# Value projection spread over two warm-up steps, a second PSUM bank for the closing output tiles, and a shorter tail for the last LayerNorm tile

A Trainium2 kernel in raw Bass, reviewed for correctness before it was run.

## The reference

~~~python
import numpy as np
import jax
import jax.numpy as jnp
def _softmax(x, axis=-1):
    return jax.nn.softmax(x, axis=axis)
def _gelu(x):
    return jax.nn.gelu(x, approximate=True)
def _silu(x):
    return jax.nn.silu(x)
def _sigmoid(x):
    return jax.nn.sigmoid(x)
def _layernorm(x, axis=-1, eps=1e-05):
    m = jnp.mean(x, axis=axis, keepdims=True)
    v = jnp.var(x, axis=axis, keepdims=True)
    return (x - m) / jnp.sqrt(v + eps)
def _scatter_add(tgt, idx, src, axis=0):
    return tgt.at[idx].add(src)
def _segment_sum(src, seg, n):
    return jax.ops.segment_sum(src, seg, n)
kernel_name = 'mk_xattn_seq_d1_seqx_r2_13e2b8'
def setup_inputs(seed: int=0):
    np.random.seed(seed)
    _w = jnp.asarray
    def _rec_inputs():
        import jax
        import jax.numpy as jnp
        _rk = jax.random.key(seed)
        x = -0.0002928 + 1 * jax.random.normal(jax.random.fold_in(_rk, 1), (8, 1024, 512), jnp.float32)
        _lenS = 1024 - jax.random.randint(jax.random.fold_in(_rk, 7), (8,), 0, max(1, 1024 // 4) + 1, jnp.int32)
        _lenS2 = 64 - jax.random.randint(jax.random.fold_in(_rk, 8), (8,), 0, max(1, 64 // 4) + 1, jnp.int32)
        _ctx_1024P = jax.random.normal(jax.random.fold_in(_rk, 11), (8, 16, 512), jnp.float32)
        _ctx_1024c = jax.random.dirichlet(jax.random.fold_in(_rk, 511), 0.3 * jnp.ones((16,), jnp.float32), (8, 64))
        _ctx_1024t = jnp.einsum('bsk,bkd->bsd', _ctx_1024c, _ctx_1024P)
        _ctx_1024t = _ctx_1024t * jax.lax.rsqrt(jnp.mean(jnp.square(_ctx_1024t)) + 1e-12) * 0.953939
        ctx_1024 = -1.39393e-06 + 0.999914 * (_ctx_1024t + 0.3 * jax.random.normal(jax.random.fold_in(_rk, 611), (8, 64, 512), jnp.float32))
        return (x, ctx_1024)
    x, ctx_1024 = _rec_inputs()
    def _L0_xattn_setup():
        import jax, jax.numpy as jnp
        import numpy as np
        D_MODEL = 512
        NUM_HEADS = 16
        D_K = D_MODEL // NUM_HEADS
        LN_EPS = 1e-05
        key = jax.random.key(seed)
        ks = jax.random.split(key, 9)
        B, S = (2, 1024)
        scale = 1.0 / np.sqrt(D_MODEL)
        return {'query': jax.random.normal(ks[0], (B, S, D_MODEL), jnp.float32), 'key': jax.random.normal(ks[1], (B, S, D_MODEL), jnp.float32), 'value': jax.random.normal(ks[2], (B, S, D_MODEL), jnp.float32), 'w_q': jax.random.normal(ks[3], (D_MODEL, D_MODEL), jnp.float32) * scale, 'w_k': jax.random.normal(ks[4], (D_MODEL, D_MODEL), jnp.float32) * scale, 'w_v': jax.random.normal(ks[5], (D_MODEL, D_MODEL), jnp.float32) * scale, 'w_o': jax.random.normal(ks[6], (D_MODEL, D_MODEL), jnp.float32) * scale, 'b_o': jnp.zeros((D_MODEL,), jnp.float32), 'ln_gamma': jnp.ones((D_MODEL,), jnp.float32), 'ln_beta': jnp.zeros((D_MODEL,), jnp.float32)}
    _L0_xattn_all = _L0_xattn_setup()
    _L0_xattn_in = {k: v for k, v in _L0_xattn_all.items() if k in ('w_q', 'w_k', 'w_v', 'w_o', 'b_o', 'ln_gamma', 'ln_beta')}
    del _L0_xattn_all
    return {'x': x, 'ctx_1024': ctx_1024, 'L0_xattn_w_q': _L0_xattn_in['w_q'], 'L0_xattn_w_k': _L0_xattn_in['w_k'], 'L0_xattn_w_v': _L0_xattn_in['w_v'], 'L0_xattn_w_o': _L0_xattn_in['w_o'], 'L0_xattn_b_o': _L0_xattn_in['b_o'], 'L0_xattn_ln_gamma': _L0_xattn_in['ln_gamma'], 'L0_xattn_ln_beta': _L0_xattn_in['ln_beta']}
def reference(x, ctx_1024, L0_xattn_w_q, L0_xattn_w_k, L0_xattn_w_v, L0_xattn_w_o, L0_xattn_b_o, L0_xattn_ln_gamma, L0_xattn_ln_beta):
    import jax
    import jax.numpy as jnp
    def _L0_xattn_ref(query, key, value, w_q, w_k, w_v, w_o, b_o, ln_gamma, ln_beta):
        import jax, jax.numpy as jnp
        import numpy as np
        D_MODEL = 512
        NUM_HEADS = 16
        D_K = D_MODEL // NUM_HEADS
        LN_EPS = 1e-05
        B, S, _ = query.shape
        Q = (query @ w_q.T).reshape(B, S, NUM_HEADS, D_K).transpose(0, 2, 1, 3)
        K = (key @ w_k.T).reshape(B, -1, NUM_HEADS, D_K).transpose(0, 2, 1, 3)
        V = (value @ w_v.T).reshape(B, -1, NUM_HEADS, D_K).transpose(0, 2, 1, 3)
        scores = jnp.einsum('bhqd,bhkd->bhqk', Q, K) / np.sqrt(D_K)
        attn = jax.nn.softmax(scores, axis=-1)
        ctx = jnp.einsum('bhqk,bhkd->bhqd', attn, V)
        ctx = ctx.transpose(0, 2, 1, 3).reshape(B, S, D_MODEL)
        out = ctx @ w_o.T + b_o
        x = out + query
        mu = jnp.mean(x, axis=-1, keepdims=True)
        var = jnp.mean(jnp.square(x - mu), axis=-1, keepdims=True)
        return (x - mu) * jax.lax.rsqrt(var + LN_EPS) * ln_gamma + ln_beta
    x = _L0_xattn_ref(x, ctx_1024, ctx_1024, L0_xattn_w_q, L0_xattn_w_k, L0_xattn_w_v, L0_xattn_w_o, L0_xattn_b_o, L0_xattn_ln_gamma, L0_xattn_ln_beta)
    return x
_drawn_inputs = setup_inputs
def setup_inputs(seed=0):
    import zlib
    import numpy as np
    out = dict(_drawn_inputs(seed))
    spreads = {'L0_xattn_b_o': (0.0, 0.1),
     'L0_xattn_ln_gamma': (1.0, 0.2),
     'L0_xattn_ln_beta': (0.0, 0.1)}
    factors = {}
    for name, (base, spread) in spreads.items():
        noise = np.random.default_rng([zlib.crc32(name.encode()), seed]).standard_normal(out[name].shape)
        drawn = base * np.exp(spread * noise) if base else spread * noise
        out[name] = jnp.asarray(drawn.astype(out[name].dtype))
    for name, factor in factors.items():
        out[name] = (out[name] * factor).astype(out[name].dtype)
    return out
~~~

## The kernel before

This version passed the check below.

~~~python
from collections import namedtuple
from contextlib import ExitStack
import concourse.bass as bass
from concourse import mybir
Step = namedtuple("Step", "c odd batch split stage1 stage2 output next_keys next_values")
def cross_attention_kernel(nc, xT, x, ctxT, wqT, wkT, wvT, woT, b_o, gamma, beta, out):
    fp32, fp32r = mybir.dt.float32, mybir.dt.float32r
    ALU, ACT, AX = mybir.AluOpType, mybir.ActivationFunctionType, mybir.AxisListType
    P = 128
    DM, ROWS = xT.shape
    CTX_ROWS = ctxT.shape[1]
    BATCHES, HEADS = 8, 16
    KEYS = CTX_ROWS // BATCHES
    DK = DM // HEADS
    KT = DM // P
    CHUNK = 512
    CHUNKS = ROWS // CHUNK
    G = KT
    HG = HEADS // G
    PAIRS = HG // 2
    UNITS = 2
    UH = UNITS * HG
    TILES = CHUNKS * G
    SCALE = float(DK) ** -0.5
    EPS = 1e-5
    assert CHUNKS == 2 * BATCHES and G == CHUNK // P and 2 * KEYS == P and KT * P == DM
    def step_of(c, odd, batch, whole=False):
        if whole:
            return Step(c, odd, batch, True, True, True, True, not odd, odd)
        return Step(c, odd, batch, 0 <= c + 2 < CHUNKS, 0 <= c + 1 < CHUNKS, 0 <= c < CHUNKS,
                    0 <= c - 1 < CHUNKS, not odd and 0 <= batch + 1 < BATCHES, odd and 0 <= batch < BATCHES)
    def all_slots(slot):
        def quarters(eng_step, before):
            for g in range(G):
                slot(eng_step, g, before if g == 0 else eng_step, (g - 1) % G)
        return quarters
    def all_steps(eng, slot):
        quarters = all_slots(slot)
        def fixed(c):
            return step_of(c, c % 2, (c + 1) // 2)
        for c in range(-2, 3):
            quarters(fixed(c), fixed(c - 1))
        with eng.Fori(1, BATCHES - 2) as i:
            even, odd = step_of(2 * i, 0, i, whole=True), step_of(2 * i + 1, 1, i + 1, whole=True)
            quarters(odd, even)
            quarters(step_of(2 * i + 2, 0, i + 1, whole=True), odd)
        for c in range(CHUNKS - 3, CHUNKS + 1):
            quarters(fixed(c), fixed(c - 1))
        slot(fixed(CHUNKS + 1), 0, fixed(CHUNKS), G - 1)
    def wait(eng, sem, value):
        if not isinstance(value, int) or value > 0:
            eng.wait_ge(sem, value)
    xT_v = xT.rearrange("(k p) n -> k p n", p=P)
    ctxT_v, wqT_v, wkT_v, wvT_v, woT_v = (
        a.rearrange("(k p) n -> k p n", p=P) for a in (ctxT, wqT, wkT, wvT, woT))
    with ExitStack() as ctx:
        def sb(name, shape, dt, stack=ctx):
            return stack.enter_context(nc.sbuf_tensor(name, shape, dt))
        def sem(name):
            return ctx.enter_context(nc.semaphore(name))
        wq_hi, wq_lo = sb("wq_hi", [P, KT, DM], fp32r), sb("wq_lo", [P, KT, DM], fp32r)
        wo_hi, wo_lo = sb("wo_hi", [P, KT, DM], fp32r), sb("wo_lo", [P, KT, DM], fp32r)
        keys_hi, keys_lo = sb("keys_hi", [P, G, CTX_ROWS], fp32r), sb("keys_lo", [P, G, CTX_ROWS], fp32r)
        values = sb("values", [P, BATCHES, HEADS // 2, DK], fp32)
        kbd_hi, kbd_lo = sb("kbd_hi", [P, G, HG * KEYS], fp32r), sb("kbd_lo", [P, G, HG * KEYS], fp32r)
        vbd_hi, vbd_lo = sb("vbd_hi", [P, G, PAIRS * P], fp32r), sb("vbd_lo", [P, G, PAIRS * P], fp32r)
        bias_row, gamma_row, beta_row = (sb(n, [P, DM], fp32) for n in ("bias_row", "gamma_row", "beta_row"))
        ident = sb("ident", [P, P], fp32)
        minus_half = sb("minus_half", [P, 1], fp32)
        xT_raw = sb("xT_raw", [P, KT, CHUNK], fp32)
        x_hi, x_lo = sb("x_hi", [P, 2, KT, CHUNK], fp32r), sb("x_lo", [P, 2, KT, CHUNK], fp32r)
        q_hi, q_lo = sb("q_hi", [P, 2, CHUNK], fp32r), sb("q_lo", [P, 2, CHUNK], fp32r)
        shifted = sb("shifted", [P, UNITS, CHUNK], fp32)
        row_max, row_sum, row_inv = (sb(n, [P, UNITS, UH], fp32) for n in ("row_max", "row_sum", "row_inv"))
        pT_hi, pT_lo = sb("pT_hi", [P, PAIRS, CHUNK], fp32r), sb("pT_lo", [P, PAIRS, CHUNK], fp32r)
        x_raw = sb("x_raw", [P, 2, DM], fp32)
        z = sb("z", [P, 2, DM], fp32)
        y = sb("y", [P, 2, DM], fp32)
        stats = sb("stats", [P, 2, 6], fp32)
        mean_var = sb("mean_var", [P, 2, 2], fp32)
        neg_mean, var_eps, rstd, shift = (sb(n, [P, 2], fp32) for n in ("neg_mean", "var_eps", "rstd", "shift"))
        with ExitStack() as first:
            ctx_raw, wk_raw, wv_raw, wqo_raw = (
                sb(n, [P, KT, DM], fp32, first) for n in ("ctx_raw", "wk_raw", "wv_raw", "wqo_raw"))
        c_hi, c_lo = sb("c_hi", [P, 2, G, CHUNK], fp32r), sb("c_lo", [P, 2, G, CHUNK], fp32r)
        probs = sb("probs", [P, G, G, HG * KEYS], fp32)
        psum = {n: ctx.enter_context(nc.psum_tensor(n, [P, 512], fp32))
                for n in ("ps_q0", "ps_q1", "ps_s0", "ps_s1", "ps_t0", "ps_t1", "ps_c", "ps_o")}
        ps_q = [psum["ps_q0"], psum["ps_q1"]]
        ps_s = [psum["ps_s0"], psum["ps_s1"]]
        ps_t = [psum["ps_t0"], psum["ps_t1"]]
        ps_c, ps_o = psum["ps_c"], psum["ps_o"]
        ps_k = [ps_q[0], ps_q[1], ps_s[0], ps_s[1]]
        ps_v = [ps_t[0], ps_t[1], ps_c, ps_o]
        ctx_loaded, wk_loaded, wv_loaded, wq_loaded, wo_loaded = (
            [sem(f"{n}_loaded{k}") for k in range(KT)] for n in ("ctx", "wk", "wv", "wq", "wo"))
        rows_loaded = sem("rows_loaded")
        xT_loaded = [sem(f"xT_loaded{k}") for k in range(KT)]
        x_loaded = [sem(f"x_loaded{s}") for s in range(2)]
        y_stored = [sem(f"y_stored{s}") for s in range(2)]
        blocks_zeroed, ident_zeroed, ident_done = sem("blocks_zeroed"), sem("ident_zeroed"), sem("ident_done")
        keys_product, keys_hi_done, keys_lo_done = sem("keys_product"), sem("keys_hi_done"), sem("keys_lo_done")
        values_product, values_done = sem("values_product"), sem("values_done")
        wq_hi_done, wq_lo_done, wo_hi_done, wo_lo_done = (
            sem(n) for n in ("wq_hi_done", "wq_lo_done", "wo_hi_done", "wo_lo_done"))
        x_hi_done, x_lo_done = sem("x_hi_done"), sem("x_lo_done")
        q_product, q_hi_done, q_lo_done = sem("q_product"), sem("q_hi_done"), sem("q_lo_done")
        kbd_done, vbd_hi_done, vbd_lo_done = sem("kbd_done"), sem("vbd_hi_done"), sem("vbd_lo_done")
        scores_done, max_done, shifted_done, exp_done = (
            sem(n) for n in ("scores_done", "max_done", "shifted_done", "exp_done"))
        sum_done, inv_done, probs_done = sem("sum_done"), sem("inv_done"), sem("probs_done")
        pT_done, pT_hi_done, pT_lo_done = sem("pT_done"), sem("pT_hi_done"), sem("pT_lo_done")
        c_product, c_hi_done, c_lo_done = sem("c_product"), sem("c_hi_done"), sem("c_lo_done")
        o_product, biased_done, z_done = sem("o_product"), sem("biased_done"), sem("z_done")
        stats_done, mean_var_done, moments_done = sem("stats_done"), sem("mean_var_done"), sem("moments_done")
        rstd_done, shift_done, normed_done, scaled_done, y_done = (
            sem(n) for n in ("rstd_done", "shift_done", "normed_done", "scaled_done", "y_done"))
        def value_blocks(t, half, g):
            return t[64 * half:64 * half + 64, g, :].rearrange("p (x c) -> p x c", c=64)[
                :, 0:4:3, DK * half:DK * half + DK]
        block = ctx.enter_context(nc.Block())
        @block.sync
        def _(sp):
            for k in range(KT):
                sp.dma_start(ctx_raw[:, k, :], ctxT_v[k, :, :]).then_inc(ctx_loaded[k], 16)
            for k in range(KT):
                sp.dma_start(xT_raw[:, k, :], xT_v[k, :, 0:CHUNK]).then_inc(xT_loaded[k], 16)
            for k in range(KT):
                sp.dma_start(wv_raw[:, k, :], wvT_v[k, :, :]).then_inc(wv_loaded[k], 16)
            for row, src in ((bias_row, b_o), (gamma_row, gamma), (beta_row, beta)):
                sp.dma_start(row[:, :], src.partition_broadcast(P)).then_inc(rows_loaded, 16)
            for s in range(2):
                sp.dma_start(x_raw[:, s, :], x[s * P:(s + 1) * P, :]).then_inc(x_loaded[s], 16)
            for k in range(KT):
                sp.wait_ge(wq_lo_done, k + 1)
                sp.dma_start(wqo_raw[:, k, :], woT_v[k, :, :]).then_inc(wo_loaded[k], 16)
            def slot(st, g, before, gb):
                c = st.c
                tile = 4 * (c - 1) + g
                if (st.output or before.output) and (not isinstance(c, int) or tile > 1):
                    wait(sp, y_done, tile - 1)
                    sp.dma_start(out[bass.ds(P * (tile - 2), P), :], y[:, g % 2, :]).then_inc(y_stored[g % 2], 16)
                if st.output and (not isinstance(c, int) or tile + 2 < TILES):
                    wait(sp, biased_done, tile + 1)
                    sp.dma_start(x_raw[:, g % 2, :], x[bass.ds(P * (tile + 2), P), :]
                                 ).then_inc(x_loaded[g % 2], 16)
                if st.split and (not isinstance(c, int) or c + 3 < CHUNKS):
                    wait(sp, x_lo_done, 4 * (c + 2) + g + 1)
                    sp.dma_start(xT_raw[:, g, :], xT_v[g, :, bass.ds(CHUNK * (c + 3), CHUNK)]
                                 ).then_inc(xT_loaded[g], 16)
            all_steps(sp, slot)
            sp.wait_ge(y_done, TILES)
            sp.dma_start(out[P * (TILES - 1):P * TILES, :], y[:, 1, :]).then_inc(y_stored[1], 16)
            for s in range(2):
                sp.wait_ge(y_stored[s], 16 * TILES // 2)
        @block.tensor
        def _(pe):
            for g in range(G):
                for k in range(KT):
                    if g == 0:
                        pe.wait_ge(wk_loaded[k], 16)
                        pe.wait_ge(ctx_loaded[k], 16)
                    mm = nc.tensor.matmul(ps_k[g][:, :], wk_raw[:, k, g * P:(g + 1) * P], ctx_raw[:, k, :],
                                          start=(k == 0), stop=(k == KT - 1))
                mm.then_inc(keys_product, 1)
            def project_values(b2):
                for k in range(KT):
                    pe.wait_ge(wv_loaded[k], 16)
                    mm = nc.tensor.matmul(ps_v[b2][:, :], ctx_raw[:, k, b2 * P:(b2 + 1) * P], wv_raw[:, k, :],
                                          start=(k == 0), stop=(k == KT - 1))
                mm.then_inc(values_product, 1)
            def three_passes(dst, pairs):
                last = len(pairs) * 3 - 1
                n = 0
                for (l_hi, l_lo), (r_hi, r_lo) in pairs:
                    for lhs, rhs in ((l_lo, r_hi), (l_hi, r_lo), (l_hi, r_hi)):
                        mm = nc.tensor.matmul(dst, lhs, rhs, start=(n == 0), stop=(n == last))
                        n += 1
                return mm
            def slot(st, g, before, gb):
                c = st.c
                if st.stage1:
                    n = 4 * (c + 1) + g
                    par = 1 - st.odd
                    if g == 0:
                        wait(pe, x_lo_done, n + 4)
                        if isinstance(c, int) and c == -1:
                            pe.wait_ge(wq_lo_done, KT)
                    if isinstance(c, int) and c == -1:
                        pe.wait_ge(keys_lo_done, g + 1)
                    wait(pe, q_lo_done, n - 1)
                    three_passes(ps_q[g % 2][:, :], [
                        ((wq_hi[:, k, g * P:(g + 1) * P], wq_lo[:, k, g * P:(g + 1) * P]),
                         (x_hi[:, par, k, :], x_lo[:, par, k, :])) for k in range(KT)]).then_inc(q_product, 1)
                if isinstance(c, int) and c == -1:
                    project_values(g)
                if st.stage2:
                    n = 8 * c + 2 * g
                    wait(pe, probs_done, n + 2)
                    if isinstance(c, int) and c == 0 and g == 0:
                        pe.wait_ge(ident_done, 1)
                        pe.wait_ge(values_done, 4)
                    for pair in range(PAIRS):
                        wait(pe, pT_lo_done, n + pair - 1)
                        for t in range(G):
                            mm = nc.tensor.transpose(ps_t[pair][:, t * P:(t + 1) * P],
                                                     probs[:, g, t, pair * P:(pair + 1) * P], ident[:, :])
                        mm.then_inc(pT_done, 1)
                if st.output:
                    n = 4 * (c - 1) + g
                    par = 1 - st.odd
                    if g == 0:
                        wait(pe, c_lo_done, n + 4)
                        if isinstance(c, int) and c == 1:
                            pe.wait_ge(wo_lo_done, KT)
                    wait(pe, z_done, n)
                    three_passes(ps_o[:, :], [
                        ((c_hi[:, par, k, g * P:(g + 1) * P], c_lo[:, par, k, g * P:(g + 1) * P]),
                         (wo_hi[:, k, :], wo_lo[:, k, :])) for k in range(KT)]).then_inc(o_product, 1)
                if st.stage1:
                    n = 4 * (c + 1) + g
                    wait(pe, q_lo_done, n + 1)
                    if st.odd:
                        wait(pe, kbd_done, 4 * st.batch + g + 1)
                    for u in range(UNITS):
                        wait(pe, shifted_done, 2 * n + u - 1)
                        for t in range(2):
                            rows = slice((2 * u + t) * P, (2 * u + t + 1) * P)
                            mm = three_passes(ps_s[u][:, t * 256:(t + 1) * 256], [
                                ((q_hi[:, g % 2, rows], q_lo[:, g % 2, rows]),
                                 (kbd_hi[:, g, :], kbd_lo[:, g, :]))])
                        mm.then_inc(scores_done, 1)
                if st.stage2:
                    n = 4 * c + g
                    wait(pe, pT_lo_done, 2 * n + 2)
                    wait(pe, c_lo_done, n)
                    if not st.odd:
                        wait(pe, vbd_lo_done, 4 * st.batch + g + 1)
                    three_passes(ps_c[:, :], [
                        ((vbd_hi[:, g, pair * P:(pair + 1) * P], vbd_lo[:, g, pair * P:(pair + 1) * P]),
                         (pT_hi[:, pair, :], pT_lo[:, pair, :])) for pair in range(PAIRS)]).then_inc(c_product, 1)
            all_steps(pe, slot)
        @block.scalar
        def _(act):
            def to_hi(dst, src):
                return nc.scalar.activation(dst, src, ACT.Copy)
            for k in range(KT):
                act.dma_start(wk_raw[:, k, :], wkT_v[k, :, :]).then_inc(wk_loaded[k], 16)
            for k in range(KT):
                act.dma_start(wqo_raw[:, k, :], wqT_v[k, :, :]).then_inc(wq_loaded[k], 16)
            for k in range(KT):
                act.wait_ge(wq_loaded[k], 16)
                to_hi(wq_hi[:, k, :], wqo_raw[:, k, :]).then_inc(wq_hi_done, 1)
            def enter_values(batch, c, g):
                wait(act, c_product, 4 * c + g + 1)
                if isinstance(c, int) and c == -1:
                    act.wait_ge(values_done, 1)
                for half in range(2):
                    src = values[64 * half:64 * half + 64, bass.ds(batch, 1), PAIRS * g:PAIRS * (g + 1), :]
                    last = to_hi(value_blocks(vbd_hi, half, g), src.rearrange("p b r d -> p (b r) d"))
                last.then_inc(vbd_hi_done, 1)
            def exponentials(before, gb, u):
                n = 8 * (before.c + 1) + 2 * gb
                if u == 0:
                    wait(act, pT_done, n - 6)
                wait(act, shifted_done, n + u + 1)
                nc.scalar.activation(
                    probs[:, gb, 2 * u:2 * u + 2, :],
                    shifted[:, u, :].rearrange("p (t n) -> p t n", t=2),
                    ACT.Exp, scale=SCALE).then_inc(exp_done, 1)
            def slot(st, g, before, gb):
                c, cb = st.c, before.c
                if before.stage2:
                    if gb == 0:
                        wait(act, o_product, 4 * (cb - 1))
                    wait(act, c_product, 4 * cb + gb + 1)
                    to_hi(c_hi[:, before.odd, gb, :], ps_c[:, :]).then_inc(c_hi_done, 1)
                if st.split:
                    wait(act, xT_loaded[g], 16 * (c + 3))
                    if g == 0:
                        wait(act, q_product, 4 * c + 4)
                    to_hi(x_hi[:, st.odd, g, :], xT_raw[:, g, :]).then_inc(x_hi_done, 1)
                if isinstance(c, int) and c == -2:
                    act.wait_ge(keys_product, g + 1)
                    to_hi(keys_hi[:, g, :], ps_k[g][:, :]).then_inc(keys_hi_done, 1)
                if before.stage1:
                    exponentials(before, gb, 0)
                if st.stage1:
                    n = 4 * (c + 1) + g
                    wait(act, scores_done, 2 * (n - 1))
                    wait(act, q_product, n + 1)
                    to_hi(q_hi[:, g % 2, :], ps_q[g % 2][:, :]).then_inc(q_hi_done, 1)
                if before.stage1:
                    exponentials(before, gb, 1)
                if st.stage2:
                    wait(act, c_product, 4 * c + g)
                    for pair in range(PAIRS):
                        wait(act, pT_done, 8 * c + 2 * g + pair + 1)
                        to_hi(pT_hi[:, pair, :], ps_t[pair][:, :]).then_inc(pT_hi_done, 1)
                if before.output:
                    n = 4 * (cb - 1) + gb
                    s = gb % 2
                    wait(act, shift_done, n + 1)
                    wait(act, y_stored[s], 16 * (2 * (cb - 1) + gb // 2))
                    nc.scalar.activation(y[:, s, :], z[:, s, :], ACT.Identity, bias=shift[:, s:s + 1],
                                         scale=rstd[:, s:s + 1]).then_inc(normed_done, 1)
                if before.next_keys:
                    wait(act, scores_done, 8 * (cb + 1) + 2 * gb + 2)
                    if isinstance(cb, int) and cb == -2:
                        act.wait_ge(keys_lo_done, gb + 1)
                        act.wait_ge(blocks_zeroed, 4)
                    for whole, bd in ((keys_hi, kbd_hi), (keys_lo, kbd_lo)):
                        for j in range(HG):
                            rows = slice(DK * j, DK * j + DK)
                            last = to_hi(bd[rows, gb, KEYS * j:KEYS * (j + 1)],
                                         whole[rows, gb, bass.ds(KEYS * (before.batch + 1), KEYS)].bitcast(fp32))
                    last.then_inc(kbd_done, 1)
                if before.next_values:
                    enter_values(before.batch, cb, gb)
                if isinstance(c, int) and c == -1:
                    act.wait_ge(values_product, g + 1)
                    for b in range(2):
                        for half in range(2):
                            src = ps_v[g][KEYS * b:KEYS * (b + 1), :].rearrange(
                                "p (r h d) -> p r h d", h=2, d=DK)[:, :, half, :]
                            last = nc.scalar.activation(
                                values[64 * half:64 * half + 64, 2 * g + b, :, :], src, ACT.Copy)
                    last.then_inc(values_done, 1)
                if isinstance(c, int) and c == 0:
                    act.wait_ge(wo_loaded[g], 16)
                    to_hi(wo_hi[:, g, :], wqo_raw[:, g, :]).then_inc(wo_hi_done, 1)
            all_steps(act, slot)
        @block.vector
        def _(dve):
            def to_lo(dst, whole, hi):
                return nc.vector.tensor_tensor(dst, whole, hi.bitcast(fp32), ALU.subtract)
            for t in (kbd_hi, kbd_lo, vbd_hi, vbd_lo):
                nc.vector.memset(t[:, :, :].bitcast(fp32), 0.0).then_inc(blocks_zeroed, 1)
            for k in range(KT):
                dve.wait_ge(wq_hi_done, k + 1)
                to_lo(wq_lo[:, k, :], wqo_raw[:, k, :], wq_hi[:, k, :]).then_inc(wq_lo_done, 1)
            def enter_values(batch, g):
                dve.wait_ge(vbd_hi_done, 4 * batch + g + 1)
                for half in range(2):
                    src = values[64 * half:64 * half + 64, bass.ds(batch, 1), PAIRS * g:PAIRS * (g + 1), :]
                    last = to_lo(value_blocks(vbd_lo, half, g), src.rearrange("p b r d -> p (b r) d"),
                                 value_blocks(vbd_hi, half, g))
                last.then_inc(vbd_lo_done, 1)
            def maximum(before, gb, u):
                dve.wait_ge(scores_done, 8 * (before.c + 1) + 2 * gb + u + 1)
                nc.vector.tensor_reduce(row_max[:, u, :], ps_s[u][:, :].rearrange("p (h k) -> p h k", k=KEYS),
                                        axis=AX.X, op=ALU.max).then_inc(max_done, 1)
            def less_maximum(before, gb, u):
                n = 8 * (before.c + 1) + 2 * gb + u
                dve.wait_ge(max_done, n + 1)
                wait(dve, exp_done, n - 1)
                nc.vector.tensor_tensor(
                    shifted[:, u, :].rearrange("p (h k) -> p h k", k=KEYS),
                    ps_s[u][:, :].rearrange("p (h k) -> p h k", k=KEYS),
                    row_max[:, u, :].unsqueeze(2).to_broadcast([P, UH, KEYS]),
                    ALU.subtract).then_inc(shifted_done, 1)
            def exp_sum(before, gb, u):
                dve.wait_ge(exp_done, 8 * (before.c + 1) + 2 * gb + u + 1)
                nc.vector.tensor_reduce(
                    row_sum[:, u, :].rearrange("p (t h) -> p t h", t=2),
                    probs[:, gb, 2 * u:2 * u + 2, :].rearrange("p t (h k) -> p t h k", k=KEYS),
                    axis=AX.X, op=ALU.add).then_inc(sum_done, 1)
            def slot(st, g, before, gb):
                c, cb = st.c, before.c
                if isinstance(c, int) and c == -2:
                    dve.wait_ge(keys_hi_done, g + 1)
                    to_lo(keys_lo[:, g, :], ps_k[g][:, :], keys_hi[:, g, :]).then_inc(keys_lo_done, 1)
                if before.stage1:
                    maximum(before, gb, 0)
                if before.output:
                    dve.wait_ge(stats_done, 4 * (cb - 1) + gb + 1)
                if before.stage1:
                    maximum(before, gb, 1)
                if before.output:
                    nc.vector.bn_aggr(mean_var[:, gb % 2, :], stats[:, gb % 2, :]).then_inc(mean_var_done, 1)
                if before.stage1:
                    less_maximum(before, gb, 0)
                    less_maximum(before, gb, 1)
                if before.output:
                    s = gb % 2
                    dve.wait_ge(mean_var_done, 4 * (cb - 1) + gb + 1)
                    nc.vector.tensor_scalar(var_eps[:, s:s + 1], mean_var[:, s, 1:2], EPS, None, ALU.add)
                    nc.vector.tensor_scalar(neg_mean[:, s:s + 1], mean_var[:, s, 0:1], -1.0, None,
                                            ALU.mult).then_inc(moments_done, 1)
                if before.stage2:
                    dve.wait_ge(c_hi_done, 4 * cb + gb + 1)
                    to_lo(c_lo[:, before.odd, gb, :], ps_c[:, :], c_hi[:, before.odd, gb, :]).then_inc(c_lo_done, 1)
                if before.stage1:
                    exp_sum(before, gb, 0)
                if st.stage1:
                    dve.wait_ge(q_hi_done, 4 * (c + 1) + g + 1)
                    to_lo(q_lo[:, g % 2, :], ps_q[g % 2][:, :], q_hi[:, g % 2, :]).then_inc(q_lo_done, 1)
                if before.stage1:
                    exp_sum(before, gb, 1)
                if st.stage2:
                    dve.wait_ge(pT_hi_done, 8 * c + 2 * g + 1)
                    to_lo(pT_lo[:, 0, :], ps_t[0][:, :], pT_hi[:, 0, :]).then_inc(pT_lo_done, 1)
                if before.stage1:
                    n = 8 * (cb + 1) + 2 * gb
                    dve.wait_ge(sum_done, n + 2)
                    wait(dve, probs_done, n)
                    nc.vector.reciprocal(row_inv[:, :, :], row_sum[:, :, :]).then_inc(inv_done, 1)
                if st.stage2:
                    dve.wait_ge(pT_hi_done, 8 * c + 2 * g + 2)
                    to_lo(pT_lo[:, 1, :], ps_t[1][:, :], pT_hi[:, 1, :]).then_inc(pT_lo_done, 1)
                if before.next_values:
                    enter_values(before.batch, gb)
                if st.output:
                    n = 4 * (c - 1) + g
                    s = g % 2
                    dve.wait_ge(o_product, n + 1)
                    dve.wait_ge(biased_done, n + 1)
                    nc.vector.tensor_tensor(z[:, s, :], ps_o[:, :], z[:, s, :], ALU.add).then_inc(z_done, 1)
                    dve.wait_ge(z_done, n + 1)
                    nc.vector.bn_stats(stats[:, s, :], z[:, s, :]).then_inc(stats_done, 1)
                if isinstance(c, int) and c == 0:
                    dve.wait_ge(wo_hi_done, g + 1)
                    to_lo(wo_lo[:, g, :], wqo_raw[:, g, :], wo_hi[:, g, :]).then_inc(wo_lo_done, 1)
            all_steps(dve, slot)
        @block.gpsimd
        def _(pool):
            nc.gpsimd.memset(minus_half[:, :], -0.5)
            nc.gpsimd.memset(ident[:, :], 0.0).then_inc(ident_zeroed, 1)
            pool.wait_ge(ident_zeroed, 1)
            nc.gpsimd.affine_select(out=ident[:, :], in_=ident[:, :], compare_op=ALU.not_equal, fill=1.0,
                                    base=0, pattern=[[-1, P]], channel_multiplier=1).then_inc(ident_done, 1)
            pool.wait_ge(ident_done, 1)
            def slot(st, g, before, gb):
                c, cb = st.c, before.c
                if st.split:
                    n = 4 * (c + 2) + g
                    pool.wait_ge(x_hi_done, n + 1)
                    nc.gpsimd.tensor_tensor(x_lo[:, st.odd, g, :], xT_raw[:, g, :],
                                            x_hi[:, st.odd, g, :].bitcast(fp32), ALU.subtract
                                            ).then_inc(x_lo_done, 1)
                if before.output:
                    n = 4 * (cb - 1) + gb
                    s = gb % 2
                    pool.wait_ge(moments_done, n + 1)
                    nc.gpsimd.tensor_tensor(rstd[:, s:s + 1], var_eps[:, s:s + 1], minus_half[:, :], ALU.pow
                                            ).then_inc(rstd_done, 1)
                    pool.wait_ge(rstd_done, n + 1)
                    nc.gpsimd.tensor_tensor(shift[:, s:s + 1], neg_mean[:, s:s + 1], rstd[:, s:s + 1], ALU.mult
                                            ).then_inc(shift_done, 1)
                if st.output:
                    n = 4 * (c - 1) + g
                    s = g % 2
                    if isinstance(c, int) and c == 1 and g == 0:
                        pool.wait_ge(rows_loaded, 48)
                    wait(pool, x_loaded[s], 16 * (2 * (c - 1) + g // 2 + 1))
                    wait(pool, normed_done, n - 1)
                    nc.gpsimd.tensor_tensor(z[:, s, :], x_raw[:, s, :], bias_row[:, :], ALU.add
                                            ).then_inc(biased_done, 1)
                if before.stage1:
                    pool.wait_ge(inv_done, 4 * (cb + 1) + gb + 1)
                    for u in range(UNITS):
                        part = probs[:, gb, 2 * u:2 * u + 2, :].rearrange("p t (h k) -> p t h k", k=KEYS)
                        inv = row_inv[:, u, :].rearrange("p (t h) -> p t h", t=2)
                        nc.gpsimd.tensor_tensor(part, part, inv.unsqueeze(3).to_broadcast([P, 2, HG, KEYS]),
                                                ALU.mult).then_inc(probs_done, 1)
                if before.output:
                    n = 4 * (cb - 1) + gb
                    s = gb % 2
                    pool.wait_ge(normed_done, n + 1)
                    nc.gpsimd.tensor_tensor(y[:, s, :], y[:, s, :], gamma_row[:, :], ALU.mult
                                            ).then_inc(scaled_done, 1)
                    pool.wait_ge(scaled_done, n + 1)
                    nc.gpsimd.tensor_tensor(y[:, s, :], y[:, s, :], beta_row[:, :], ALU.add
                                            ).then_inc(y_done, 1)
            all_steps(pool, slot)
def kernel(x, ctx_1024, L0_xattn_w_q, L0_xattn_w_k, L0_xattn_w_v, L0_xattn_w_o, L0_xattn_b_o,
           L0_xattn_ln_gamma, L0_xattn_ln_beta):
    import numpy as np
    import concourse.bacc as bacc
    from concourse.bass_utils import run_bass_kernel_spmd
    x = np.asarray(x)
    rows = x.reshape(-1, x.shape[-1])
    ctx_rows = np.asarray(ctx_1024).reshape(-1, x.shape[-1])
    arrays = {"xT": rows.T, "x": rows, "ctxT": ctx_rows.T,
              "wqT": np.asarray(L0_xattn_w_q).T, "wkT": np.asarray(L0_xattn_w_k).T,
              "wvT": np.asarray(L0_xattn_w_v).T, "woT": np.asarray(L0_xattn_w_o).T,
              "b_o": np.asarray(L0_xattn_b_o), "gamma": np.asarray(L0_xattn_ln_gamma),
              "beta": np.asarray(L0_xattn_ln_beta)}
    arrays = {f"in_{name}": np.ascontiguousarray(a) for name, a in arrays.items()}
    nc = bacc.Bacc("TRN2", target_bir_lowering=False, num_devices=1)
    args = [nc.dram_tensor(name, a.shape, mybir.dt.from_np(a.dtype), kind="ExternalInput").ap()
            for name, a in arrays.items()]
    out = nc.dram_tensor("out", rows.shape, mybir.dt.from_np(rows.dtype), kind="ExternalOutput").ap()
    cross_attention_kernel(nc, *args, out)
    result = run_bass_kernel_spmd(nc, [arrays], core_ids=[0])
    return result.results[0]["out"].reshape(x.shape)
~~~

## The change

The change smooths the pipeline's start by issuing the 16 value-projection matmuls in small groups over steps -1 and 0 instead of four per slot in step -1. The last two value tiles go through `ps_o`, which is idle until step 1. At the end, output tiles alternate between `ps_o` and the then-unused `ps_s[0]`, so TensorE need not wait for each bank to drain. The final tile is scaled, normalised and shifted by two fused VectorE instructions instead of passing through ScalarE and two GpSimd instructions.

~~~diff
--- before.py
+++ after.py
@@ -46,8 +46,10 @@
             quarters(step_of(2 * i + 2, 0, i + 1, whole=True), odd)
         for c in range(CHUNKS - 3, CHUNKS + 1):
             quarters(fixed(c), fixed(c - 1))
         slot(fixed(CHUNKS + 1), 0, fixed(CHUNKS), G - 1)
+    def last_tile(st, g):
+        return isinstance(st.c, int) and st.c == CHUNKS and g == G - 1
     def wait(eng, sem, value):
         if not isinstance(value, int) or value > 0:
             eng.wait_ge(sem, value)
     xT_v = xT.rearrange("(k p) n -> k p n", p=P)
@@ -90,9 +92,11 @@
         ps_s = [psum["ps_s0"], psum["ps_s1"]]
         ps_t = [psum["ps_t0"], psum["ps_t1"]]
         ps_c, ps_o = psum["ps_c"], psum["ps_o"]
         ps_k = [ps_q[0], ps_q[1], ps_s[0], ps_s[1]]
-        ps_v = [ps_t[0], ps_t[1], ps_c, ps_o]
+        ps_v = [ps_t[0], ps_t[1], ps_o, ps_o]
+        def output_bank(c, g):
+            return ps_s[0] if isinstance(c, int) and c >= CHUNKS - 1 and g % 2 else ps_o
         ctx_loaded, wk_loaded, wv_loaded, wq_loaded, wo_loaded = (
             [sem(f"{n}_loaded{k}") for k in range(KT)] for n in ("ctx", "wk", "wv", "wq", "wo"))
         rows_loaded = sem("rows_loaded")
         xT_loaded = [sem(f"xT_loaded{k}") for k in range(KT)]
@@ -114,8 +118,9 @@
         o_product, biased_done, z_done = sem("o_product"), sem("biased_done"), sem("z_done")
         stats_done, mean_var_done, moments_done = sem("stats_done"), sem("mean_var_done"), sem("moments_done")
         rstd_done, shift_done, normed_done, scaled_done, y_done = (
             sem(n) for n in ("rstd_done", "shift_done", "normed_done", "scaled_done", "y_done"))
+        last_scaled_done, last_y_done = sem("last_scaled_done"), sem("last_y_done")
         def value_blocks(t, half, g):
             return t[64 * half:64 * half + 64, g, :].rearrange("p (x c) -> p x c", c=64)[
                 :, 0:4:3, DK * half:DK * half + DK]
         block = ctx.enter_context(nc.Block())
@@ -148,9 +153,9 @@
                     wait(sp, x_lo_done, 4 * (c + 2) + g + 1)
                     sp.dma_start(xT_raw[:, g, :], xT_v[g, :, bass.ds(CHUNK * (c + 3), CHUNK)]
                                  ).then_inc(xT_loaded[g], 16)
             all_steps(sp, slot)
-            sp.wait_ge(y_done, TILES)
+            sp.wait_ge(last_y_done, 1)
             sp.dma_start(out[P * (TILES - 1):P * TILES, :], y[:, 1, :]).then_inc(y_stored[1], 16)
             for s in range(2):
                 sp.wait_ge(y_stored[s], 16 * TILES // 2)
         @block.tensor
@@ -162,14 +167,17 @@
                         pe.wait_ge(ctx_loaded[k], 16)
                     mm = nc.tensor.matmul(ps_k[g][:, :], wk_raw[:, k, g * P:(g + 1) * P], ctx_raw[:, k, :],
                                           start=(k == 0), stop=(k == KT - 1))
                 mm.then_inc(keys_product, 1)
-            def project_values(b2):
-                for k in range(KT):
+            def project_values(first, count):
+                for b2, k in (divmod(n, KT) for n in range(first, first + count)):
+                    if b2 == 3 and k == 0:
+                        pe.wait_ge(values_done, 3)
                     pe.wait_ge(wv_loaded[k], 16)
                     mm = nc.tensor.matmul(ps_v[b2][:, :], ctx_raw[:, k, b2 * P:(b2 + 1) * P], wv_raw[:, k, :],
                                           start=(k == 0), stop=(k == KT - 1))
-                mm.then_inc(values_product, 1)
+                    if k == KT - 1:
+                        mm.then_inc(values_product, 1)
             def three_passes(dst, pairs):
                 last = len(pairs) * 3 - 1
                 n = 0
                 for (l_hi, l_lo), (r_hi, r_lo) in pairs:
@@ -192,30 +200,38 @@
                     three_passes(ps_q[g % 2][:, :], [
                         ((wq_hi[:, k, g * P:(g + 1) * P], wq_lo[:, k, g * P:(g + 1) * P]),
                          (x_hi[:, par, k, :], x_lo[:, par, k, :])) for k in range(KT)]).then_inc(q_product, 1)
                 if isinstance(c, int) and c == -1:
-                    project_values(g)
+                    project_values(2 * g, 2)
                 if st.stage2:
                     n = 8 * c + 2 * g
                     wait(pe, probs_done, n + 2)
                     if isinstance(c, int) and c == 0 and g == 0:
                         pe.wait_ge(ident_done, 1)
-                        pe.wait_ge(values_done, 4)
+                        pe.wait_ge(values_done, 2)
                     for pair in range(PAIRS):
                         wait(pe, pT_lo_done, n + pair - 1)
                         for t in range(G):
                             mm = nc.tensor.transpose(ps_t[pair][:, t * P:(t + 1) * P],
                                                      probs[:, g, t, pair * P:(pair + 1) * P], ident[:, :])
                         mm.then_inc(pT_done, 1)
+                if isinstance(c, int) and c == 0:
+                    project_values(8 + 2 * g, 1)
                 if st.output:
                     n = 4 * (c - 1) + g
                     par = 1 - st.odd
                     if g == 0:
                         wait(pe, c_lo_done, n + 4)
                         if isinstance(c, int) and c == 1:
                             pe.wait_ge(wo_lo_done, KT)
-                    wait(pe, z_done, n)
-                    three_passes(ps_o[:, :], [
+                    if isinstance(c, int) and c == 1 and g == 0:
+                        pe.wait_ge(values_done, 4)
+                    if isinstance(c, int) and c >= CHUNKS - 1 and (c, g) != (CHUNKS - 1, 0):
+                        pe.wait_ge(z_done, n - 1)
+                        pe.wait_ge(shifted_done, 8 * CHUNKS)
+                    else:
+                        wait(pe, z_done, n)
+                    three_passes(output_bank(c, g)[:, :], [
                         ((c_hi[:, par, k, g * P:(g + 1) * P], c_lo[:, par, k, g * P:(g + 1) * P]),
                          (wo_hi[:, k, :], wo_lo[:, k, :])) for k in range(KT)]).then_inc(o_product, 1)
                 if st.stage1:
                     n = 4 * (c + 1) + g
@@ -229,8 +245,10 @@
                             mm = three_passes(ps_s[u][:, t * 256:(t + 1) * 256], [
                                 ((q_hi[:, g % 2, rows], q_lo[:, g % 2, rows]),
                                  (kbd_hi[:, g, :], kbd_lo[:, g, :]))])
                         mm.then_inc(scores_done, 1)
+                if isinstance(c, int) and c == 0:
+                    project_values(9 + 2 * g, 1)
                 if st.stage2:
                     n = 4 * c + g
                     wait(pe, pT_lo_done, 2 * n + 2)
                     wait(pe, c_lo_done, n)
@@ -296,9 +314,9 @@
                     wait(act, c_product, 4 * c + g)
                     for pair in range(PAIRS):
                         wait(act, pT_done, 8 * c + 2 * g + pair + 1)
                         to_hi(pT_hi[:, pair, :], ps_t[pair][:, :]).then_inc(pT_hi_done, 1)
-                if before.output:
+                if before.output and not last_tile(before, gb):
                     n = 4 * (cb - 1) + gb
                     s = gb % 2
                     wait(act, shift_done, n + 1)
                     wait(act, y_stored[s], 16 * (2 * (cb - 1) + gb // 2))
@@ -314,19 +332,20 @@
                             rows = slice(DK * j, DK * j + DK)
                             last = to_hi(bd[rows, gb, KEYS * j:KEYS * (j + 1)],
                                          whole[rows, gb, bass.ds(KEYS * (before.batch + 1), KEYS)].bitcast(fp32))
                     last.then_inc(kbd_done, 1)
+                if isinstance(c, int) and c in (-1, 0) and g % 2:
+                    b2 = 2 * (c + 1) + g // 2
+                    act.wait_ge(values_product, b2 + 1)
+                    for b in range(2):
+                        for half in range(2):
+                            src = ps_v[b2][KEYS * b:KEYS * (b + 1), :].rearrange(
+                                "p (r h d) -> p r h d", h=2, d=DK)[:, :, half, :]
+                            last = nc.scalar.activation(
+                                values[64 * half:64 * half + 64, 2 * b2 + b, :, :], src, ACT.Copy)
+                    last.then_inc(values_done, 1)
                 if before.next_values:
                     enter_values(before.batch, cb, gb)
-                if isinstance(c, int) and c == -1:
-                    act.wait_ge(values_product, g + 1)
-                    for b in range(2):
-                        for half in range(2):
-                            src = ps_v[g][KEYS * b:KEYS * (b + 1), :].rearrange(
-                                "p (r h d) -> p r h d", h=2, d=DK)[:, :, half, :]
-                            last = nc.scalar.activation(
-                                values[64 * half:64 * half + 64, 2 * g + b, :, :], src, ACT.Copy)
-                    last.then_inc(values_done, 1)
                 if isinstance(c, int) and c == 0:
                     act.wait_ge(wo_loaded[g], 16)
                     to_hi(wo_hi[:, g, :], wqo_raw[:, g, :]).then_inc(wo_hi_done, 1)
             all_steps(act, slot)
@@ -386,8 +405,19 @@
                     dve.wait_ge(mean_var_done, 4 * (cb - 1) + gb + 1)
                     nc.vector.tensor_scalar(var_eps[:, s:s + 1], mean_var[:, s, 1:2], EPS, None, ALU.add)
                     nc.vector.tensor_scalar(neg_mean[:, s:s + 1], mean_var[:, s, 0:1], -1.0, None,
                                             ALU.mult).then_inc(moments_done, 1)
+                if last_tile(before, gb):
+                    s = gb % 2
+                    dve.wait_ge(y_stored[s], 16 * (TILES // 2 - 1))
+                    nc.vector.scalar_tensor_tensor(out=y[:, s, :], in0=z[:, s, :], scalar=mean_var[:, s, 0:1],
+                                                   in1=gamma_row[:, :], op0=ALU.subtract, op1=ALU.mult
+                                                   ).then_inc(last_scaled_done, 1)
+                    dve.wait_ge(last_scaled_done, 1)
+                    dve.wait_ge(rstd_done, TILES)
+                    nc.vector.scalar_tensor_tensor(out=y[:, s, :], in0=y[:, s, :], scalar=rstd[:, s:s + 1],
+                                                   in1=beta_row[:, :], op0=ALU.mult, op1=ALU.add
+                                                   ).then_inc(last_y_done, 1)
                 if before.stage2:
                     dve.wait_ge(c_hi_done, 4 * cb + gb + 1)
                     to_lo(c_lo[:, before.odd, gb, :], ps_c[:, :], c_hi[:, before.odd, gb, :]).then_inc(c_lo_done, 1)
                 if before.stage1:
@@ -414,9 +444,9 @@
                     n = 4 * (c - 1) + g
                     s = g % 2
                     dve.wait_ge(o_product, n + 1)
                     dve.wait_ge(biased_done, n + 1)
-                    nc.vector.tensor_tensor(z[:, s, :], ps_o[:, :], z[:, s, :], ALU.add).then_inc(z_done, 1)
+                    nc.vector.tensor_tensor(z[:, s, :], output_bank(c, g)[:, :], z[:, s, :], ALU.add).then_inc(z_done, 1)
                     dve.wait_ge(z_done, n + 1)
                     nc.vector.bn_stats(stats[:, s, :], z[:, s, :]).then_inc(stats_done, 1)
                 if isinstance(c, int) and c == 0:
                     dve.wait_ge(wo_hi_done, g + 1)
@@ -462,9 +492,9 @@
                         part = probs[:, gb, 2 * u:2 * u + 2, :].rearrange("p t (h k) -> p t h k", k=KEYS)
                         inv = row_inv[:, u, :].rearrange("p (t h) -> p t h", t=2)
                         nc.gpsimd.tensor_tensor(part, part, inv.unsqueeze(3).to_broadcast([P, 2, HG, KEYS]),
                                                 ALU.mult).then_inc(probs_done, 1)
-                if before.output:
+                if before.output and not last_tile(before, gb):
                     n = 4 * (cb - 1) + gb
                     s = gb % 2
                     pool.wait_ge(normed_done, n + 1)
                     nc.gpsimd.tensor_tensor(y[:, s, :], y[:, s, :], gamma_row[:, :], ALU.mult
~~~

## The check

The check is the build for the chip, then a run in the instruction-level simulator with its race detector on. The run must end, and the outputs must be finite and agree with the reference within bounds. The ways it can end:

A. it passes
B. a data race: two accesses to the same memory (SBUF, PSUM or DRAM) that nothing orders, a PSUM bank conflict among them
C. a semaphore race: a wait that different increments can meet, or an increment or clear that is not ordered with a wait and can change what the wait sees
D. deadlock or hang: instructions wait on each other for ever, whether the build finds the cycle, the simulator stops, or the run times out
E. NaN or inf turns up in an output or on the way
F. wrong values: finite, but they differ from the reference by more than the check allows
G. a read of memory that was never written or still holds another tile's data, or an access out of bounds
H. the build refuses the kernel: no space, an operand or instruction that the hardware rules do not allow, or a check of the builder such as low-precision accumulation
I. the chip stops the program with an error

## The review, before the run

**SBUF reuse under the moved projection (least trusted).** `ctx_raw, wk_raw, wv_raw, wqo_raw` are entered on the inner stack `first`. That stack closes before `c_hi, c_lo` and `probs` are allocated.

- The reuse is real. Other tensors take about 150.5 KiB per partition, the four raw tensors 32, `c_hi`/`c_lo` 32 and `probs` 16.
- Without reuse that is about 230 KiB. The Trainium skill's SBUF page gives about 208 KiB usable.
- If allocation grows upward, 16 KiB `c_hi` covers `ctx_raw` then `wk_raw`, and `c_lo` covers `wv_raw` then `wqo_raw`. So `c_hi[:, 0, k, :]` is `ctx_raw[:, k, :]`, and `c_lo[:, 0, k, :]` is `wv_raw[:, k, :]`.

Previously every read of `ctx_raw` and `wv_raw` ended in step -1, before the first `c_hi` write in step 0. Now `project_values(8 + 2 * g, 1)` and `project_values(9 + 2 * g, 1)` read both during step 0.

ScalarE writes `c_hi[:, 0, gb, :]` in slot gb+1 after `wait(act, c_product, 4 * cb + gb + 1)`. VectorE then writes `c_lo[:, 0, gb, :]`.

- b2=2 (n=8..11): k=0,1 are read in slot 0 and k=2,3 in slot 1. Each read precedes the `c_product` that permits the overwrite, so it is safe.
- b2=3, k=0 (n=12, slot 2): `values_done` 3 comes after ScalarE's slot-1 `c_hi` write, so the matmul reads attention context instead of input. This is ordered but wrong.
- b2=3, k=1 (n=13): it follows the slot-2 scores and their `q_lo_done` wait, so it is again ordered after the overwrite and wrong.
- b2=3, k=2 (n=14, slot 3): ScalarE may write `c_hi[:, 0, 2, :]` once `c_product` is 3, posted at the end of PE slot 2. Before n=14, PE waits only for `q_lo_done` 6, `probs_done` 8, `pT_lo_done` 5 and 6, and the long-satisfied `wv_loaded`. None follows ScalarE's slot-3 write, and that write does not wait for n=14. The two are unordered, and so is VectorE's `c_lo[:, 0, 2, :]` against `wv_raw[:, 2, :]`.
- b2=3, k=3 (n=15): it precedes `c_product` 4, so it is safe.

The race detector should stop at the k=2 pair. Without it, values for batches 6 and 7 would be wrong. If allocation grew downward, parity 1 would alias `ctx_raw` and `wv_raw`, and the change would be safe here.

**PSUM for values.** `ps_t` is drained before the transposes by `values_done` 2. `ps_o` is drained between b2=2 and b2=3 by `values_done` 3, and before step 1's output by `values_done` 4. Each accumulation group stays open across other matmuls, but those use other banks.

**Value counts.** PE posts `values_product` at (-1,1), (-1,3), (0,1) and (0,3). ScalarE copies in the same slots, after the work PE needs to get there, so there is no cycle. The copy now precedes `enter_values`, so `values_done` 1 is available in slot (-1,1). Batches 4 to 7 are entered much later.

**Closing output banks.** `shifted_done` reaches 2·64 = 128 = `8 * CHUNKS`, so `ps_s[0]` is free. From tile 58 on, tile n waits for `z_done` n-1, meaning tile n-2, the previous user of its bank, has been read. Step 15 slot 0 keeps the stricter wait because tile 55 also used `ps_o`.

**Last tile.** `last_tile` matches only c=16, g=3.
- `y_done` ends at 63, and SP's largest wait on it is 63. The last store waits on `last_y_done`.
- `y_stored[1]` at 16·31 covers tiles 1 to 61.
- `rstd_done` still reaches 64.
- No wait needs `normed_done` 64; the largest is 62.
- `gamma_row` and `beta_row` are ordered through GpSimd's `rows_loaded` wait and `biased_done`.
- In-place `y` is guarded by `last_scaled_done`.
- (z - mean)·gamma·rstd + beta is the right formula. Operands are fp32, start at partition 0, and have suitable shapes.

**Semaphores.** There are about 75, each compute semaphore has one incrementing engine, and none is cleared.

Chances: A 10%, B 72%, C 1%, D 2%, E 1%, F 9%, G 4%, H 1%, I 0%.

Forecast: B

## The result

The version read memory that it had not written, or went out of bounds.

~~~text
RuntimeError: Attempt to read data for sbuf tensor ctx_raw (id: 42) accessed memory that's potentially conflicting with
  - c_hi (line 60, 
~~~

## The repair

A later version passed the same check. Against the failing version:

~~~diff
--- before.py
+++ after.py
@@ -76,15 +76,18 @@
         row_max, row_sum, row_inv = (sb(n, [P, UNITS, UH], fp32) for n in ("row_max", "row_sum", "row_inv"))
         pT_hi, pT_lo = sb("pT_hi", [P, PAIRS, CHUNK], fp32r), sb("pT_lo", [P, PAIRS, CHUNK], fp32r)
         x_raw = sb("x_raw", [P, 2, DM], fp32)
-        z = sb("z", [P, 2, DM], fp32)
-        y = sb("y", [P, 2, DM], fp32)
         stats = sb("stats", [P, 2, 6], fp32)
         mean_var = sb("mean_var", [P, 2, 2], fp32)
         neg_mean, var_eps, rstd, shift = (sb(n, [P, 2], fp32) for n in ("neg_mean", "var_eps", "rstd", "shift"))
         with ExitStack() as first:
-            ctx_raw, wk_raw, wv_raw, wqo_raw = (
-                sb(n, [P, KT, DM], fp32, first) for n in ("ctx_raw", "wk_raw", "wv_raw", "wqo_raw"))
-        c_hi, c_lo = sb("c_hi", [P, 2, G, CHUNK], fp32r), sb("c_lo", [P, 2, G, CHUNK], fp32r)
+            wk_raw, wq_raw, ctx_raw, wv_raw, wo_raw = (
+                sb(n, [P, KT, DM], fp32, first) for n in ("wk_raw", "wq_raw", "ctx_raw", "wv_raw", "wo_raw"))
+        c_hi, c_lo = [None, None], [None, None]
+        for odd in range(2):
+            c_hi[odd] = sb(f"c_hi{odd}", [P, G, CHUNK], fp32r)
+            c_lo[odd] = sb(f"c_lo{odd}", [P, G, CHUNK], fp32r)
+        z = sb("z", [P, 2, DM], fp32)
+        y = sb("y", [P, 2, DM], fp32)
         probs = sb("probs", [P, G, G, HG * KEYS], fp32)
         psum = {n: ctx.enter_context(nc.psum_tensor(n, [P, 512], fp32))
                 for n in ("ps_q0", "ps_q1", "ps_s0", "ps_s1", "ps_t0", "ps_t1", "ps_c", "ps_o")}
@@ -137,8 +140,7 @@
             for s in range(2):
                 sp.dma_start(x_raw[:, s, :], x[s * P:(s + 1) * P, :]).then_inc(x_loaded[s], 16)
             for k in range(KT):
-                sp.wait_ge(wq_lo_done, k + 1)
-                sp.dma_start(wqo_raw[:, k, :], woT_v[k, :, :]).then_inc(wo_loaded[k], 16)
+                sp.dma_start(wo_raw[:, k, :], woT_v[k, :, :]).then_inc(wo_loaded[k], 16)
             def slot(st, g, before, gb):
                 c = st.c
                 tile = 4 * (c - 1) + g
@@ -231,7 +233,7 @@
                     else:
                         wait(pe, z_done, n)
                     three_passes(output_bank(c, g)[:, :], [
-                        ((c_hi[:, par, k, g * P:(g + 1) * P], c_lo[:, par, k, g * P:(g + 1) * P]),
+                        ((c_hi[par][:, k, g * P:(g + 1) * P], c_lo[par][:, k, g * P:(g + 1) * P]),
                          (wo_hi[:, k, :], wo_lo[:, k, :])) for k in range(KT)]).then_inc(o_product, 1)
                 if st.stage1:
                     n = 4 * (c + 1) + g
@@ -265,10 +267,10 @@
             for k in range(KT):
                 act.dma_start(wk_raw[:, k, :], wkT_v[k, :, :]).then_inc(wk_loaded[k], 16)
             for k in range(KT):
-                act.dma_start(wqo_raw[:, k, :], wqT_v[k, :, :]).then_inc(wq_loaded[k], 16)
+                act.dma_start(wq_raw[:, k, :], wqT_v[k, :, :]).then_inc(wq_loaded[k], 16)
             for k in range(KT):
                 act.wait_ge(wq_loaded[k], 16)
-                to_hi(wq_hi[:, k, :], wqo_raw[:, k, :]).then_inc(wq_hi_done, 1)
+                to_hi(wq_hi[:, k, :], wq_raw[:, k, :]).then_inc(wq_hi_done, 1)
             def enter_values(batch, c, g):
                 wait(act, c_product, 4 * c + g + 1)
                 if isinstance(c, int) and c == -1:
@@ -292,7 +294,7 @@
                     if gb == 0:
                         wait(act, o_product, 4 * (cb - 1))
                     wait(act, c_product, 4 * cb + gb + 1)
-                    to_hi(c_hi[:, before.odd, gb, :], ps_c[:, :]).then_inc(c_hi_done, 1)
+                    to_hi(c_hi[before.odd][:, gb, :], ps_c[:, :]).then_inc(c_hi_done, 1)
                 if st.split:
                     wait(act, xT_loaded[g], 16 * (c + 3))
                     if g == 0:
@@ -347,7 +349,7 @@
                     enter_values(before.batch, cb, gb)
                 if isinstance(c, int) and c == 0:
                     act.wait_ge(wo_loaded[g], 16)
-                    to_hi(wo_hi[:, g, :], wqo_raw[:, g, :]).then_inc(wo_hi_done, 1)
+                    to_hi(wo_hi[:, g, :], wo_raw[:, g, :]).then_inc(wo_hi_done, 1)
             all_steps(act, slot)
         @block.vector
         def _(dve):
@@ -357,7 +359,7 @@
                 nc.vector.memset(t[:, :, :].bitcast(fp32), 0.0).then_inc(blocks_zeroed, 1)
             for k in range(KT):
                 dve.wait_ge(wq_hi_done, k + 1)
-                to_lo(wq_lo[:, k, :], wqo_raw[:, k, :], wq_hi[:, k, :]).then_inc(wq_lo_done, 1)
+                to_lo(wq_lo[:, k, :], wq_raw[:, k, :], wq_hi[:, k, :]).then_inc(wq_lo_done, 1)
             def enter_values(batch, g):
                 dve.wait_ge(vbd_hi_done, 4 * batch + g + 1)
                 for half in range(2):
@@ -419,7 +421,7 @@
                                                    ).then_inc(last_y_done, 1)
                 if before.stage2:
                     dve.wait_ge(c_hi_done, 4 * cb + gb + 1)
-                    to_lo(c_lo[:, before.odd, gb, :], ps_c[:, :], c_hi[:, before.odd, gb, :]).then_inc(c_lo_done, 1)
+                    to_lo(c_lo[before.odd][:, gb, :], ps_c[:, :], c_hi[before.odd][:, gb, :]).then_inc(c_lo_done, 1)
                 if before.stage1:
                     exp_sum(before, gb, 0)
                 if st.stage1:
@@ -450,7 +452,7 @@
                     nc.vector.bn_stats(stats[:, s, :], z[:, s, :]).then_inc(stats_done, 1)
                 if isinstance(c, int) and c == 0:
                     dve.wait_ge(wo_hi_done, g + 1)
-                    to_lo(wo_lo[:, g, :], wqo_raw[:, g, :], wo_hi[:, g, :]).then_inc(wo_lo_done, 1)
+                    to_lo(wo_lo[:, g, :], wo_raw[:, g, :], wo_hi[:, g, :]).then_inc(wo_lo_done, 1)
             all_steps(dve, slot)
         @block.gpsimd
         def _(pool):
~~~

## Which parts matter

Each of these was run through the same check:

- only the part of the repair at lines 295 to 295 (from `to_hi(c_hi[:, before.odd, gb, :], ps_c[:, :]).then_inc(c_hi_done, 1)`) of the failing version: was refused by the build ("AssertionError: activation partition size mismatch: AP[0] has 2 partitions, AP[1] has 128 partitions /   line 42, in all_steps: quarters(fixed(c), fixed(c - 1)) /   line 35, in quarters: slot(eng_step, g, before if g == 0 else eng_step, (g - 1) % G)")
- the repair without its part at lines 79 to 80 (from `z = sb("z", [P, 2, DM], fp32)`) of the failing version: was refused by the build ("ValueError: Tensor name 'z' already used (TensorDebugInfo(tensor_name='z', format='NHC', shape=VecI64([128, 2, 512]))) /   line 528, in kernel: cross_attention_kernel(nc, *args, out) /   line 91, in cross_attention_kernel: z = sb("z", [P, 2, DM], fp32)")

## Why

**The fault.** The four input buffers live on a stack that closes at build time:

`with ExitStack() as first:`
`ctx_raw, wk_raw, wv_raw, wqo_raw = (`

The next allocations, `c_hi, c_lo = sb("c_hi", [P, 2, G, CHUNK], fp32r), ...`, take the freed space. Each raw buffer is 4·512·4 bytes, 8 KiB per partition, and `c_hi` is 16 KiB. If tensors are laid out upward in declaration order, `c_hi[:, 0, k, :]` is the same memory as `ctx_raw[:, k, :]`. `c_lo[:, 0, k, :]` then covers `wv_raw[:, k, :]`.

Before the change, every `ctx_raw` read ended in step -1, ahead of the first `c_hi` write in step 0. The change issues `project_values(8 + 2 * g, 1)` and `project_values(9 + 2 * g, 1)` in step 0. That is matmuls 8 to 15, two per slot.

**Order of events in step 0.**
- Matmuls 8 to 11 (b2=2, k=0..3) run in slots 0 and 1. Each is issued before the `c_product` increment that permits the overwrite of its own k.
- In slot 1 ScalarE runs `to_hi(c_hi[:, before.odd, gb, :], ps_c[:, :])` with parity 0 and gb=0. Later in that slot it posts `values_done` 3.
- In slot 2, matmul 12 is b2=3, k=0. `pe.wait_ge(values_done, 3)` puts it after that write, so it reads `ctx_raw[:, 0, ...]` where `c_hi` now sits.

Matmul 12 is ordered with the write, so it is no race. It is a read of bytes that another tensor has taken, which fits the printed complaint that `ctx_raw` conflicts with `c_hi`. Matmul 13 is in the same position. Matmul 14, by contrast, is unordered against the `c_hi` write for k=2, but it stands later in TensorE's order.

**What the repair does.** Two pieces together change which memory is shared. The raw buffers are redeclared as `wk_raw, wq_raw, ctx_raw, wv_raw, wo_raw`. The context buffers become separate 8 KiB tensors in the order `c_hi0`, `c_lo0`, `c_hi1`, `c_lo1`.

Parity 0, written in step 0, then covers `wk_raw` and `wq_raw`, which are no longer read. Parity 1 covers `ctx_raw` and `wv_raw`. Its first write is in step 1, slot 1, behind a wait for `c_product` 5. TensorE posts that count after all its step-0 matmuls. This cures the fault; it does not merely silence the check. The edits of the form `c_hi[par][:, k, ...]` only follow the new declaration.

`wqo_raw` is split into `wq_raw` and `wo_raw`, and `z` and `y` move so that they lie over `wo_raw`. The size arithmetic is unchanged: the fixed tensors lose 8 KiB and the shared region grows from 48 to 56 KiB. By the code these edits do not touch the failing read. A repair without them, but otherwise consistent, was not run.

**What the part runs show.** Both were refused by the builder for incomplete edits. With line 295 alone, `c_hi` is still one tensor, so the index selects along partitions. Without lines 79 to 80, `z` is declared twice. Neither isolates the cause; they show only that the parts depend on each other.

The rest of the change, `output_bank`, `last_tile`, the new value bank order and its counts, is untouched by the repair and passed with it.

**Not settled.** The message is cut off and names no matmul. Matmul 12 as the first refused read follows from the code and an upward layout with byte-exact checking. The allocator's direction is not printed.

## On a chip

Yes: TensorE would multiply attention context instead of the input context, so the values of batches 6 and 7 would be wrong, and the k=2 part could vary with timing. This rests on the code, on an upward layout and on the overlap the tool reported; the Trainium skill's architecture overview says unsynchronised access to the same memory is a real hazard, but nothing was run on a chip.

## The review in hindsight

The review named the cause exactly: the raw buffers share memory with `c_hi` and `c_lo`, and the moved projection reads them in step 0. It chose B where the result is G.

The step that went wrong is "The race detector should stop at the k=2 pair." Four bullets earlier the review had found that at k=0 "the matmul reads attention context instead of input. This is ordered but wrong." That matmul is number 12 and precedes number 14 on TensorE. The review treated it as harmless to the check until values were compared. It did not ask whether the simulator objects to a read through a tensor whose bytes another tensor has taken, which is a refusal that needs no race.

Its own list was already in issue order, with the ordered stale read as the first fault; asking what the simulator does at that read would have pointed to G. It gave G only 4%. The PSUM banks, the semaphore counts and the last tile that it found sound are kept by the repaired version, which passed. One count in the review is off: the largest wait on `normed_done` is 63, GpSimd's wait for tile 62, not 62. That is harmless, since the semaphore reaches 63.

## What to carry to other kernels

When a change moves a read later, find every tensor that shares the reader's memory, above all buffers whose allocation scope has already closed at build time, and compare the new read with the first write to the overlapping tensor. An overlap that is properly ordered can still fail: a read after the new owner's write is a stale read, and the simulator can refuse it with no race present. Once several bad reads are found, put them in issue order on their engine and ask what the check does at the earliest one, since that one may decide which error appears.
